# A change to a kernel

A Trainium2 kernel in raw Bass. Each change is traced through the code before it is run; then its result is given, and at the end why.

## The inputs

From the reference program:

~~~python
kernel_name = 'mk_sandwich_d2_jaxref_r8_4b14be'
~~~

The reference program's inputs, by name, type and shape:

~~~text
L0_attn_seq: float32 [2, 2048, 128]
L0_attn_norm_w: float32 [128]
L0_attn_w_qkv: float32 [128, 3072]
L0_attn_pm_k: float32 [16, 16, 64]
L0_attn_pm_v: float32 [16, 16, 64]
L0_attn_w_out: float32 [1024, 128]
L0_attn_b_out: float32 [128]
L0_ffn_g1: float32 [128]
L0_ffn_g2: float32 [128]
L0_ffn_Wq: float32 [128, 128]
L0_ffn_Wkc: float32 [32, 128]
L0_ffn_Wvc: float32 [32, 128]
L0_ffn_Wo: float32 [128, 128]
L0_ffn_Wr: float32 [8, 128]
L0_ffn_expert_bias: float32 [8]
L0_ffn_sW1: float32 [128, 128]
L0_ffn_sW2: float32 [128, 128]
L0_ffn_sW3: float32 [128, 128]
L0_ffn_eW1: float32 [8, 128, 128]
L0_ffn_eW2: float32 [8, 128, 128]
L0_ffn_eW3: float32 [8, 128, 128]
L1_attn_Wq: float32 [2, 128, 128]
L1_attn_Wk: float32 [128, 128]
L1_attn_Wv: float32 [128, 128]
L1_attn_Wo: float32 [128, 256]
L1_ffn_router_W: float32 [128, 8]
L1_ffn_router_b: float32 [8]
L1_ffn_ln_g: float32 [8, 128]
L1_ffn_ln_b: float32 [8, 128]
L1_ffn_W1: float32 [8, 128, 512]
L1_ffn_b1: float32 [8, 512]
L1_ffn_W2: float32 [8, 512, 128]
L1_ffn_b2: float32 [8, 128]
~~~

## The kernel

This version passes the check below. Parts that the changes do not touch are left out, as marked.

~~~python
import numpy as np
import concourse.bass as bass
import concourse.mybir as mybir
from contextlib import ExitStack
F32 = mybir.dt.float32
F32R = mybir.dt.float32r
BF16 = mybir.dt.bfloat16
U32 = mybir.dt.uint32
ALU = mybir.AluOpType
ACT = mybir.ActivationFunctionType
AXX = mybir.AxisListType.X
P = 128
D = 128
BATCH = 2
SEQ = 2048
TILES = BATCH * SEQ // P
BT = SEQ // P
BLK = 512
BPT = BLK // P
NBLK = BATCH * SEQ // BLK
BB = SEQ // BLK
class Mem:
    def __init__(self, nc, prefix):
        self.nc, self.prefix, self.ctx, self.sems = nc, "m" + prefix, ExitStack(), []
# ... lines 25 to 32 left out
    def sb(self, name, shape, dt=F32):
        return self.ctx.enter_context(self.nc.sbuf_tensor(self.prefix + name, shape, dt))
# ... lines 35 to 37 left out
    def sem(self, name):
        s = self.nc.alloc_semaphore(self.prefix + name)
        self.sems.append(s)
        return s
# ... lines 42 to 44 left out
def matmul_split(nc, out, lhs_hi, lhs_lo, rhs_hi, rhs_lo, start=True, stop=True):
    nc.tensor.matmul(out, lhs_hi, rhs_hi, start=start, stop=False)
    nc.tensor.matmul(out, lhs_lo, rhs_hi, start=False, stop=False)
    return nc.tensor.matmul(out, lhs_hi, rhs_lo, start=False, stop=stop)
# ... lines 49 to 55 left out
SUB = 256
ST = SUB // P
SSEG = SUB // SEG
NSUB = BATCH * SEQ // SUB
# ... lines 60 to 63 left out
GROUPS = [("q", 0), ("q", 1), ("k", 0), ("k", 1), ("q", 2), ("q", 3), ("k", 2), ("k", 3)]
# ... lines 65 to 71 stand in the diff
        wl = m.sb("wl", [P, 3 * 1024], F32R)
# ... lines 73 to 78 left out
        mean = m.sb("mean", [P, TILES, 2])
        xsc = m.sb("xsc", [P, TILES])
        eps = m.sb("eps", [P, TILES])
        with Mem(nc, "a0_") as t:
            raw = t.sb("raw", [P, 3 * 1024])
# ... lines 84 to 91 left out
            CS = 2 * CT + 2
            x_in = [t.sem(f"x_in{c}") for c in range(CH)]
            w_in = t.sem("w_in")
            pm_in = t.sem("pm_in")
            c_in = t.sem("c_in")
            scaled = t.sem("scaled")
# ... lines 98 to 106 left out
            with nc.Block() as block:
# ... lines 108 to 167 left out
                def _(act):
# ... lines 169 to 172 left out
                    for s in range(1, 2 * SSEG):
                        nc.scalar.activation(kt[:, s // SSEG, :, s % SSEG, :], kt[:, 0, :, 0, :],
                                             ACT.Copy).then_inc(pm_spread, 1)
                @block.tensor
                def _(pe):
                    pe.wait_ge(c_in, 16 * 7)
                    for half in range(2):
                        for k in range(4):
# ... lines 181 to 186 stand in the diff
        tr = m.sb("tr", [P, TRS, 2, 2, SUB])
        swp = m.sb("swp", [P, SWAPS, 2, SUB])
        qt = m.sb("qt", [P, 2, PAIRS, SUB])
        v = m.sb("v", [P, 3, ST, H0 * DH0])
        e = m.sb("e", [P, ST, H0, KEYS0])
        mx = m.sb("mx", [P, ST, H0])
# ... lines 193 to 206 left out
        zeroed = m.sem("zeroed")
        xn_ready = m.sem("xn_ready")
        xt_mm = m.sem("xt_mm")
# ... lines 210 to 230 left out
        y_fin = m.sem("y_fin")
# ... lines 232 to 246 left out
        def bank_released(eng, at):
# ... lines 248 to 253 left out
            if 0 <= n < NSUB:
                if i == FILLS:
                    eng.wait_ge(y_read, n * ST + s + 1)
                else:
                    eng.wait_ge(fill_copied, (n * ST + s) * FILLS + i + 1)
        def sub(n):
            return n if 0 <= n < NSUB else None
        steps = [(sub(n), sub(n - 1), sub(n - 2), sub(n + 1)) for n in range(NSUB + 2)]
# ... lines 262 to 267 stand in the diff
                    if G >= SWAPS:
# ... lines 269 to 271 left out
                for r in range(SWAPS):
                    sp.wait_ge(swapped[r], 32 * len(range(r, NSUB * NG, SWAPS)))
            @block.vector
            def _(dve):
                def norm(b):
                    if b > 0:
                        dve.wait_ge(xt_mm, b)
                    for s in range(ST):
                        tile = tile_of(b, s)
                        nc.vector.tensor_scalar(xn[:, s, :], X[:, tile, :], mean[:, tile, 0:1], xsc[:, tile:tile + 1],
                                                ALU.subtract, ALU.mult).then_inc(xn_ready, 1)
                def low(b):
                    dve.wait_ge(xth_ready, b + 1)
                    nc.vector.tensor_tensor(xtl[:, par(b), :], turned_bank(b), xth[:, par(b), :].bitcast(F32),
                                            ALU.subtract).then_inc(xtl_ready, 1)
# ... lines 287 to 325 left out
                def finish(a, s):
# ... lines 327 to 332 left out
                    nc.vector.tensor_tensor(xs, xs, y[:, s, :], ALU.add).then_inc(y_fin, 1)
                norm(0)
                low(0)
                for b, a, z, nxt in steps:
                    live, old, older = b is not None, a is not None, z is not None
# ... lines 338 to 343 stand in the diff
                        finish(z, 0)
                    if live:
                        rope(b, 0, 1, 2)
                    if old:
# ... lines 348 to 358 left out
                    if old:
                        maxes(a, 1, 1)
                    if live:
# ... lines 362 to 369 stand in the diff
                def add(b, *gs):
# ... lines 371 to 396 left out
                for b, a, z, nxt in steps:
                    live, old, older = b is not None, a is not None, z is not None
# ... lines 399 to 402 left out
                    if old:
                        normalise(a, 0)
                    if live:
# ... lines 406 to 415 stand in the diff
                    act.wait_ge(xt_mm, b + 1)
                    nc.scalar.activation(xth[:, par(b), :], turned_bank(b), ACT.Copy).then_inc(xth_ready, 1)
                def exps(a, s, j):
                    act.wait_ge(s_max, (a * ST + s) * QUADS + j + 1)
# ... lines 420 to 438 left out
                for b, a, z, nxt in steps:
                    live, old, older = b is not None, a is not None, z is not None
# ... lines 441 to 450 left out
                    if old:
# ... lines 452 to 454 left out
                    if old:
# ... lines 456 to 461 stand in the diff
                        exps(a, 1, 0)
# ... lines 463 to 466 left out
            def _(pe):
# ... lines 468 to 485 left out
                def project(b, i):
# ... lines 487 to 496 left out
                def scores(b, s, j):
# ... lines 498 to 502 left out
                    for hf in range(2):
                        for rg in range(2):
                            rows, half = slice(64 * rg, 64 * rg + 64), slice(64 * hf, 64 * hf + 64)
# ... lines 506 to 608 left out
class Stats:
    CHUNKS = 4
# ... lines 611 to 613 left out
        self.mean = m.sb("mean", [P, TILES, 2])
        self.rs = m.sb("rs", [P, 2, TILES])
        self.r, self.rr = self.rs[:, 0, :], self.rs[:, 1, :]
# ... lines 617 to 623 left out
def stats_vector(nc, dve, X, S, eps2, mid=None, chunks=range(4)):
# ... lines 625 to 627 left out
        at = 1 + c * S.chunk_steps
        tiles = slice(c * S.CT, (c + 1) * S.CT)
# ... lines 630 to 641 left out
def stats_pool(nc, pool, S, rows=slice(0, 2), chunks=range(4)):
    n = rows.stop - rows.start
    for c in chunks:
        tiles = slice(c * S.CT, (c + 1) * S.CT)
        pool.wait_ge(S.step, 1 + (c + 1) * S.chunk_steps)
        nc.gpsimd.tensor_tensor(S.rs[:, rows, tiles], S.ve[:, rows, tiles],
                                S.half[:, 0:n * S.CT].rearrange("p (a b) -> p a b", b=S.CT),
                                ALU.pow).then_inc(S.powed, 1)
HB = 4
DK = D // HB
QROWS = 3 * DK
SCALE_B = 1.0 / np.sqrt(np.float32(DK))
KT = SEQ // P
NCH = SEQ // BLK
NE = 8
UNITS = 2 * BB
P1 = 2 * BPT * NCH
RING = 6
UQ = 256
UT = UQ // P
# ... lines 662 to 670 left out
def mqa_attention(nc, dr, X, g, S, wq, wkv, ao, later, x2):
    m = Mem(nc, "b1_")
    with m:
        xn = m.sb("xn", [P, 2, BPT, D])
        xh = m.sb("xh", [P, SEQ], F32R)
# ... lines 676 to 681 stand in the diff
        ones = m.sb("ones", [P, DK])
        pt = m.sb("pt", [P, RING, HB, UQ])
        psum = m.sb("psum", [P, SUMS, HB, UQ])
        mxp = m.sb("mxp", [P, HB * UT, NCH])
        mt = m.sb("mt", [P, UT, HB * DK])
        ots = m.sb("ots", [P, 2, UQ])
        rd = m.sb("rd", [P, UT, HB])
        p1b = m.ps("p1b", 2)
        stb = m.ps("stb", 4)
        pvb = m.ps("pvb")
        misc = m.ps("misc")
        negm = misc[:, BLK - HB * UT:BLK].rearrange("p (h t) -> p h t", t=UT)
        r_done = m.sem("r_done")
# ... lines 695 to 700 stand in the diff
        xl_ready = m.sem("xl_ready")
        kv_mm = m.sem("kv_mm")
        k_hi = m.sem("k_hi")
        k_lo = m.sem("k_lo")
        vt_ready = m.sem("vt_ready")
        vt_mm = m.sem("vt_mm")
        v_ready = m.sem("v_ready")
# ... lines 708 to 711 left out
        p1_max = m.sem("p1_max")
# ... lines 713 to 724 left out
        post_mm = m.sem("post_mm")
# ... lines 726 to 735 stand in the diff
            if b == 0:
                return p1b[:, i % 2, :]
            return misc[:, :] if i % 2 == 0 else p1b[:, 0, :]
        def v_bank(b, i):
            if b == 0:
                return (misc if i % 2 == 0 else pvb)[:, 0:BPT * DK]
# ... lines 742 to 748 left out
        LATE = {0: (2, 2), 1: (2, 2), 2: (2, 2), 3: (3, 3), 4: (2, 2)}
# ... lines 750 to 758 left out
            return u + 1, (LATE if early(u - 1) else ALL)[g][half]
# ... lines 760 to 771 stand in the diff
                                                S.rr[:, tile:tile + 1], ALU.subtract, ALU.mult).then_inc(xn_ready, 1)
                def x_low(b, i):
                    dve.wait_ge(xh_ready, b * BB + i + 1)
                    cols = slice(i * BLK, (i + 1) * BLK)
                    nc.vector.tensor_tensor(xl[:, cols], turned_bank(b, i), xh[:, cols].bitcast(F32),
                                            ALU.subtract).then_inc(xl_ready, 1)
                def kv_read(b, i):
# ... lines 779 to 783 left out
                    nc.vector.tensor_copy(vt[QROWS:P, i % 2, :], kv_bank(b, i)[QROWS:P, :]).then_inc(vt_ready, 1)
                    dve.wait_ge(k_hi, n + 1)
                    nc.vector.tensor_tensor(ks[b][DK:2 * DK, cols], kv_bank(b, i)[DK:2 * DK, :],
                                            ks[b][DK:2 * DK, cols].bitcast(F32), ALU.subtract).then_inc(k_lo, 1)
                def v_read(b, i):
# ... lines 789 to 818 stand in the diff
                                            negate=True).then_inc(m_neg, 1)
                    dve.wait_ge(m_neg, V + 1)
                    nt = negm.rearrange("p h t -> p t h")
                    hi, lo = mt[:, :, 0:HB * DK:DK], mt[:, :, 1:HB * DK:DK]
                    nc.vector.tensor_copy(hi.bitcast(F32R), nt).then_inc(m_split, 1)
# ... lines 824 to 840 left out
                def between(b, u):
# ... lines 842 to 852 left out
                    if b == 0 and u == 7:
                        later.low(nc, dve, (2,))
                    if b == 1 and u in (1, 2):
                        later.low(nc, dve, (2 + u,))
                    if b == 1 and 3 <= u < 3 + NORMS:
                        dve.wait_ge(r_done, 2)
# ... lines 859 to 868 stand in the diff
                LAST = BATCH * UNITS
# ... lines 870 to 895 left out
            def _(act):
                def x_high(b, i):
                    act.wait_ge(xt_mm, b * BB + i + 1)
                    nc.scalar.activation(xh[:, i * BLK:(i + 1) * BLK], turned_bank(b, i), ACT.Copy).then_inc(xh_ready, 1)
                def k_high(b, i):
                    n = b * BB + i
                    act.wait_ge(kv_mm, n + 1)
# ... lines 903 to 927 stand in the diff
                    for h in (2, 3):
                        nc.scalar.activation(qs[V % 3][QROWS:QROWS + 2, h, :], misc[h * DK:h * DK + 2, 0:UQ],
                                             ACT.Copy).then_inc(m_row1, 1)
                def evacuate(U):
                    act.wait_ge(den_last, U + 1)
# ... lines 933 to 940 stand in the diff
                    if U > 0:
                        evacuate(U - 1)
                    for i in range(KT):
# ... lines 944 to 948 left out
                        nc.scalar.activation(pt[:, T % RING, :, :].rearrange("p (b h) q -> p b (h q)", b=2),
                                             stb[:, 2 * (i % 2):2 * (i % 2) + 2, :], ACT.Exp,
                                             scale=float(SCALE_B)).then_inc(exp_done, 1)
# ... lines 952 to 966 left out
                        if U in LOADS and i >= 2 * TURN + 3 and i < 2 * TURN + 5:
                            k_high(1, LOADS[U][i - 2 * TURN - 3])
                evacuate(U)
            @block.gpsimd
            def _(pool):
# ... lines 972 to 977 stand in the diff
                def between(U):
                    if U in (2, 3):
                        stats_pool(nc, pool, S, rows=slice(1, 2), chunks=(U,))
                    if U in (4, 5):
                        half = slice(BT * (U - 4), BT * (U - 3))
# ... lines 983 to 1002 left out
                        adds += b - a - 1
# ... lines 1004 to 1013 stand in the diff
                    n = b * BB + i
                    cols = slice(i * BLK, (i + 1) * BLK)
                    pe.wait_ge(xh_ready, n + 1)
                    pe.wait_ge(xl_ready, n + 1)
                    matmul_split(nc, kv_bank(b, i), wkv[0][:, :], wkv[1][:, :], xh[:, cols], xl[:, cols]).then_inc(kv_mm, 1)
                def turn_values(b, i):
                    n = b * BB + i
                    if b == 0 and i >= 2:
                        pe.wait_ge(v_ready, n - 1)
                    pe.wait_ge(vt_ready, n + 1)
                    for s in range(BPT):
# ... lines 1025 to 1056 stand in the diff
                            pe.wait_ge(k_lo, BB + LOADS[V - 2][1] + 1)
                        if V == UNITS:
                            pe.wait_ge(k_lo, 2 * BB)
                    if r == 1 and V - 2 in LOADS:
                        pe.wait_ge(v_ready, BB + LOADS[V - 2][1] + 1)
# ... lines 1062 to 1071 stand in the diff
                    for t in range(UT):
                        last = nc.tensor.transpose(misc[:, t * P:(t + 1) * P], mt[:, t, :], ident[:, :])
# ... lines 1074 to 1115 left out
                def post(U):
                    pe.wait_ge(pv_evac, U + 1)
                    for t in range(UT):
                        for k in range(2):
# ... lines 1120 to 1129 stand in the diff
                done = [0] * LAST
# ... lines 1131 to 1173 left out
HR = 4
# ... lines 1175 to 1187 left out
        w1, w2, wr, wo, ebias = w["w13"], w["w2"], w["wr"], w["wo"], w["ebias"]
# ... lines 1189 to 1198 left out
            r2 = t.sb("r2", [P, NBLK, BPT])
            xn = t.sb("xn", [P, 2, BPT, D])
# ... lines 1201 to 1212 left out
            xt_mm = t.sem("xt_mm")
# ... lines 1214 to 1239 left out
                    def high(n):
                        act.wait_ge(xt_mm, n + 1)
                        nc.scalar.activation(nh[:, cols(n)], tnb[:, n % 2, :], ACT.Copy).then_inc(xh_done, 1)
# ... lines 1243 to 1255 left out
                def _(pool):
                    for n in range(NBLK):
                        pool.wait_ge(var_done, n + 1)
                        nc.gpsimd.tensor_tensor(r2[:, n, :], sv[:, n, :], S.half[:, 0:BPT], ALU.pow).then_inc(powed, 1)
# ... lines 1260 to 1274 left out
                    def low(n):
                        dve.wait_ge(xh_done, n + 1)
                        nc.vector.tensor_tensor(nl[:, cols(n)], tnb[:, n % 2, :], nh[:, cols(n)].bitcast(F32),
                                                ALU.subtract).then_inc(xl_done, 1)
# ... lines 1279 to 1349 left out
        hh = m.sb("hh", [P, HR, BLK])
# ... lines 1351 to 1411 left out
                def high(i):
                    add_ready(act, i)
                    if i >= HR:
                        act.wait_ge(down_mm, i - HR + 1)
                    nc.scalar.activation(h_hi[:, i % HR, :], hh[:, i % HR, :], ACT.Copy).then_inc(hi_done, 1)
# ... lines 1417 to 1466 left out
                def low(i):
                    dve.wait_ge(hi_done, i + 1)
                    nc.vector.tensor_tensor(h_lo[:, i % HR, :], hh[:, i % HR, :], h_hi[:, i % HR, :].bitcast(F32),
                                            ALU.subtract).then_inc(lo_done, 1)
# ... lines 1471 to 1545 left out
    def __init__(self, m, by_rows=False):
# ... lines 1547 to 1594 left out
class Router:
# ... lines 1596 to 1616 left out
    def weights(self, nc, act, h):
        T = self.of(h)
        act.wait_ge(self.step, h * self.steps + BT + 6)
        nc.scalar.activation(self.ex[:, T], self.df[:, T], ACT.Exp).then_inc(self.exps, 1)
# ... lines 1621 to 1643 left out
    def gates(self, nc, dve, h):
        T, step, iota = self.of(h), self.step, self.g["iota"]
# ... lines 1646 to 1655 left out
        for k, dst in ((0, gate), (1, oh)):
            nc.vector.tensor_tensor(dst[:, T, :], iota[:, None, :].to_broadcast([P, BT, NE]),
                                    idf[:, T, k:k + 1].to_broadcast([P, BT, NE]), ALU.is_equal).then_inc(step, 1)
            dve.wait_ge(step, c + 5 + 2 * k)
            nc.vector.tensor_tensor(dst[:, T, :], dst[:, T, :], wt[:, k, T, None].to_broadcast([P, BT, NE]),
                                    ALU.mult).then_inc(step, 1)
# ... lines 1662 to 1690 stand in the diff
        self.hi2 = m.sem("later_hi2")
        self.lo = m.sem("later_lo")
        n = 2 * (NE + 1) * D // self.PIECES
        w13 = [x[:, :, :, :].rearrange("p k e f -> p (k e f)") for x in w["w13"]]
# ... lines 1695 to 1700 stand in the diff
            nc.vector.tensor_scalar(self.parts[k][0], self.parts[k][0], self.g12[:, 1:2], None, ALU.mult).then_inc(self.scaled, 1)
    def high(self, nc, act, k):
        act.wait_ge(self.scaled, k + 1)
        nc.scalar.activation(self.parts[k][1], self.parts[k][0], ACT.Copy).then_inc(self.hi, 1)
    def low(self, nc, dve, parts):
        for k in parts:
            dve.wait_ge(self.hi, k + 1)
            nc.vector.tensor_tensor(self.parts[k][2], self.parts[k][0], self.parts[k][1].bitcast(F32),
                                    ALU.subtract).then_inc(self.lo, 1)
    def half(self, k):
        return slice(0, NE // 2) if k == 0 else slice(NE // 2, NE + 1)
    def high2(self, nc, act, k):
        act.wait_ge(self.in_, 16 * 6)
        nc.scalar.activation(self.w["w2"][0][:, self.half(k), :], self.r2[:, self.half(k), :], ACT.Copy).then_inc(self.hi2, 1)
    def low2(self, nc, pool, k):
# ... lines 1716 to 1756 stand in the diff
SENDS = (14, 17)
def causal_attention(nc, dr, X, g, W, LF):
    with Mem(nc, "c_") as m:
        NW = 2 * (1 + HC)
# ... lines 1761 to 1763 left out
        wo = m.sb("wo", [P, HC, D])
        mask = m.sb("mask", [P, P], BF16)
        room = W.room
        at = [k * BLK for k in (0, 2 * BB, 2 * BB + 2, 2 * BB + 4, 2 * BB + 8, 2 * BB + 10)]
        cs = room[:, at[0]:at[1]].rearrange("p (i two c) -> p i two c", two=2, c=BLK)
        xn = room[:, at[1]:at[2]].rearrange("p (i s d) -> p i s d", i=2, d=D)
# ... lines 1770 to 1772 left out
        with Mem(nc, "c0_") as t:
            S = Stats(m, t, g)
            raw = t.sb("raw", [P, NW, D])
            w_in = t.sem("w_in")
            c_in = t.sem("c_in")
            rot = t.sem("rot")
            hi = t.sem("hi")
            lo = t.sem("lo")
            with nc.Block() as block:
                @block.sync
                def _(sp):
                    sp.dma_start(raw[:, 0::2, :], dr["c_wkq"]).then_inc(w_in, 16)
                    for dst, src in ((wv[:, :], "c_wv"), (wo[:, :, :], "c_wo"), (mask[:, :], "mask1"),
                                     (cs[:, :, :, :], "cs1")):
                        sp.dma_start(dst, dr[src]).then_inc(c_in, 16)
                    sp.wait_ge(c_in, 16 * 4)
                @block.vector
                def _(dve):
                    def weights():
                        dve.wait_ge(w_in, 16)
                        for k in range(0, NW, 2):
                            src = raw[:, k, :].rearrange("p (n two) -> p n two", two=2)
                            dst = raw[:, k + 1, :].rearrange("p (n two) -> p n two", two=2)
# ... lines 1796 to 1802 left out
                def _(pool):
                    W.zero(nc)
                    LF.zero(nc)
                    stats_pool(nc, pool, S, rows=slice(0, 1))
                @block.scalar
                def _(act):
                    act.wait_ge(rot, NW)
                    nc.scalar.activation(wh[:, :, :], raw[:, :, :], ACT.Copy).then_inc(hi, 1)
# ... lines 1811 to 1831 left out
        xn_ready = m.sem("xn_ready")
        xt_mm = m.sem("xt_mm")
        x_copied = m.sem("x_copied")
        xl_ready = m.sem("xl_ready")
# ... lines 1836 to 1855 left out
        chunks = [(r + BPT) // BPT for r in range(KT)]
        first = [HC * sum(chunks[:r]) for r in range(KT + 1)]
        NC = first[KT]
        pairs = [(r + 2) // 2 for r in range(KT)]
# ... lines 1860 to 1884 left out
            def _(sp):
                W.tables(sp, dr)
                W.wait(sp)
# ... lines 1888 to 1951 left out
                def low(b, i):
                    dve.wait_ge(x_copied, (b * BB + i) * 2 + 2)
                    nc.vector.tensor_tensor(xl[:, i % 2, :], tb[:, i % 2, :], xh[:, i % 2, :].bitcast(F32),
                                            ALU.subtract).then_inc(xl_ready, 1)
# ... lines 1956 to 1995 left out
                def maxima(b, r, todo):
                    for h, c in todo:
                        chunk_max(b, r, h, c)
                        if c == chunks[r] - 1:
                            bias(b, r, h)
# ... lines 2001 to 2058 left out
                def load(b):
                    for q in range(NR):
                        pool.wait_ge(rope_mul, b * NR + q + 1)
                        if q >= 2:
                            pool.wait_ge(rope_lo, b * NR + q - 1)
                        nc.gpsimd.tensor_tensor(rp[:, q % 2, :], tr[:, q % 2, 0, :], tr[:, q % 2, 1, :], ALU.add)\
                            .then_inc(rope_add, 1)
# ... lines 2066 to 2156 left out
                def turn_in(b, i):
                    for s in range(BPT):
                        pe.wait_ge(xn_ready, (b * BB + i) * BPT + s + 1)
                        last = nc.tensor.transpose(tb[:, i % 2, s * P:(s + 1) * P], xn[:, i % 2, s, :], ident[:, :])
                    last.then_inc(xt_mm, 1)
# ... lines 2162 to 2280 left out
ORDER = list(range(TILES))
# ... lines 2282 to 2284 left out
CHUNKS = ((0, 8), (8, 16), (16, 20), (20, 28), (28, 32))
STEPS_AT = [1 + sum(2 * (b - a) + 3 for a, b in CHUNKS[:c]) for c in range(len(CHUNKS) + 1)]
# ... lines 2287 to 2295 left out
LATE = ITEMS - FIRST
# ... lines 2297 to 2299 left out
V_G = V_B2 + 1
V_B = V_G + 1
WRING = 5
XRING = 13
# ... lines 2304 to 2334 left out
        for dst, src in ((self.wr[:, :], "d_wr"), (self.rbias[:, :], "d_rbias"), (self.tri[:, :], "d_tri"), (self.ones[:, :], "d_ones"),
                         (self.table[:, :], "d_table"), (self.ids[:, :, :], "d_ids")):
# ... lines 2337 to 2366 left out
        self.X, self.W, self.g = X, W, g
        self.S = Stats(m, m, g)
# ... lines 2369 to 2387 left out
        self.zeroed = m.sem("zeroed")
# ... lines 2389 to 2405 left out
        S = self.S
# ... lines 2407 to 2409 left out
        S = self.S
        at, n = STEPS_AT[c], CHUNKS[c][1] - CHUNKS[c][0]
        tiles = slice(*CHUNKS[c])
# ... lines 2413 to 2421 left out
        S = self.S
        n = CHUNKS[c][1] - CHUNKS[c][0]
        tiles = slice(*CHUNKS[c])
# ... lines 2425 to 2433 left out
        S, inv, nbias = self.S, self.inv, self.nbias
        a, b, powers = PARTS[part]
        tiles = slice(a, b)
# ... lines 2437 to 2449 left out
        S = self.S
# ... lines 2451 to 2590 left out
        table, S = W.table, F.S
# ... lines 2592 to 2605 left out
        at = m.sb("at", [P, LATE, 2 * NE])
        which = m.sb("which", [P, LATE])
# ... lines 2608 to 2631 left out
        zeroed = m.sem("zeroed")
# ... lines 2633 to 2636 left out
        xt_mm = m.sem("xt_mm")
# ... lines 2638 to 2660 left out
                def weights(j):
                    if j >= WRING:
                        sp.wait_ge(yt_done, j - WRING + 1)
                    expert = nc.values_load(slot_u[0:1, 0, j:j + 1], engines=[mybir.EngineType.SP], min_val=0, max_val=NE - 1,
                                            skip_runtime_bounds_check_because="the table's entries count eight sums at most and wrap")
                    sp.dma_start(wslot[:, j % WRING, None, :], dr["d_weights"][:, bass.ds(expert, 1), :]).then_inc(ws_in[j % WRING], 16)
# ... lines 2667 to 3028 left out
def host_layout(a):
# ... lines 3030 to 3048 left out
    for h in range(H0):
        rows = slice((h % 2) * DH0, (h % 2 + 1) * DH0)
# ... lines 3051 to 3054 left out
    wq, wkc, wvc = a["L0_ffn_Wq"].T, a["L0_ffn_Wkc"].T, a["L0_ffn_Wvc"].T
# ... lines 3056 to 3080 left out
    for at, name in ((V_B2, "b2"), (V_G, "ln_g"), (V_B, "ln_b")):
# ... lines 3082 to 3086 left out
def build_program(nc, dr, out):
    with Mem(nc, "g_") as gm:
# ... lines 3089 to 3096 stand in the diff
            causal_attention(nc, dr, X, g, W, F)
            ffn_layer1(nc, dr, X, g, W, F, out)
def kernel(**inputs):
# ... lines 3100 to 3103 left out
    dr = {k: nc.dram_tensor(k, v.shape, mybir.dt.from_np(v.dtype), kind="ExternalInput").ap()
          for k, v in arrays.items()}
    out = nc.dram_tensor("out", (BATCH * SEQ, D), F32, kind="ExternalOutput").ap()
    dr["d_xs"] = nc.dram_tensor("d_xs", ((BLOCKS + 1) * RS, RW), F32, kind="Internal").ap()
    dr["d_ret"] = nc.dram_tensor("d_ret", (TRASH + 2 * TILES * P, D), F32, kind="Internal").ap()
    dr["b_gates"] = nc.dram_tensor("b_gates", (NBLK, NE, BLK), F32, kind="Internal").ap()
# ... lines 3110 to 3112 left out
~~~

## The check

Each version is built for the chip and then run in the instruction-level simulator with its race detector on. The run must end, and the outputs must be finite and agree with the reference within bounds. A version can fail by a data race, a semaphore race, a deadlock, NaN or inf, wrong values, a read of memory that it has not written, or a refusal by the build. The simulator fills memory that was never written with NaN and refuses most reads of bytes that still belong to an earlier tile.

## Change 1, to the kernel above

~~~diff
--- before.py
+++ after.py
@@ -65,7 +65,7 @@
 NG = len(GROUPS)
 SWAPS = 3
 TRS = 3
-def local_attention(nc, dr, X, g):
+def local_attention(nc, dr, X, g, B):
     m = Mem(nc, "a_")
     with m:
         wh = m.sb("wh", [P, 3 * 1024], F32R)
@@ -181,6 +181,8 @@
                             last = nc.tensor.matmul(pp[:, half, 0:D], pmvT[:, 4 * half + k, :],
                                                     wout[:, 4 * half + k, :], start=(k == 0), stop=(k == 3))
                     last.then_inc(pm_mm, 1)
+        rq = m.sb("rq", [P, HB * QROWS])
+        rkv = m.sb("rkv", [P, P])
         xn = m.sb("xn", [P, ST, D])
         xth = m.sb("xth", [P, 2, SUB], F32R)
         xtl = m.sb("xtl", [P, 2, SUB], F32R)
@@ -262,6 +264,7 @@
         with nc.Block() as block:
             @block.sync
             def _(sp):
+                B.load(sp, dr, rq, rkv)
                 for G in range(NSUB * NG):
                     r = G % SWAPS
                     sp.wait_ge(rope_mul, 2 * G + 1)
@@ -338,6 +341,10 @@
                     if old:
                         maxes(a, 0, 0)
                         maxes(a, 0, 1)
+                    if a == NSUB - 1:
+                        dve.wait_ge(y_fin, 2 * ST * (NSUB // 2))
+                        stats_vector(nc, dve, X, B.S, 1e-6, None, (0,))
+                        B.scale(nc, dve, rq, rkv)
                     if nxt is not None:
                         norm(nxt)
                     if older:
@@ -362,8 +369,14 @@
                         rope(b, 5, 6, 7)
                     if older:
                         finish(z, 1)
+                    if a == NSUB - 1:
+                        B.low(nc, dve, rq, rkv)
                     if old:
                         softmax_back(a, 1)
+                    if a == NSUB - 1:
+                        dve.wait_ge(y_fin, 2 * ST * (NSUB - 1))
+                        stats_vector(nc, dve, X, B.S, 1e-6, None, (1,))
+                    if old:
                         out_read(a, 0)
             @block.gpsimd
             def _(pool):
@@ -406,10 +419,14 @@
                         add(b, 3)
                     if older:
                         power(z, 1)
+                    if a == NSUB - 1:
+                        stats_pool(nc, pool, B.S, rows=slice(1, 2), chunks=(0,))
                     if live:
                         add(b, 4, 5, 6, 7)
                     if old:
                         normalise(a, 1)
+                    if a == NSUB - 1:
+                        stats_pool(nc, pool, B.S, rows=slice(1, 2), chunks=(1,))
             @block.scalar
             def _(act):
                 def high(b):
@@ -456,6 +473,8 @@
                         exps(a, 0, 1)
                     if older:
                         evacuate(z, 1, 5, 6)
+                    if a == NSUB - 1:
+                        B.high(nc, act, rq, rkv)
                     if nxt is not None:
                         high(nxt)
                     if old:
@@ -676,6 +695,7 @@
         xl = m.sb("xl", [P, SEQ], F32R)
         ks = [m.sb(f"ks{b}", [QROWS + 2, SEQ], F32R) for b in range(BATCH)]
         nbias = m.sb("nbias", [P, BT])
+        nfirst = m.sb("nfirst", [P, 2 * BPT])
         qs = [m.sb(f"qs{w}", [QROWS + 2, HB, UQ], F32R) for w in range(3)]
         vt = m.sb("vt", [P, 2, BLK])
         v1 = [m.sb(f"v1{b}", [P, KT, DK]) for b in range(BATCH)]
@@ -695,6 +715,8 @@
         normed = m.sem("normed")
         zeroed = m.sem("zeroed")
         shifted = m.sem("shifted")
+        shifted_first = m.sem("shifted_first")
+        xn_later = m.sem("xn_later")
         xn_ready = m.sem("xn_ready")
         xt_mm = m.sem("xt_mm")
         xh_ready = m.sem("xh_ready")
@@ -726,10 +748,16 @@
         rd_done = m.sem("rd_done")
         post_done = m.sem("post_done")
         PAIRS_OF_TILES = KT // 2
-        def pass_bank(r):
+        def pass_bank(V, r):
+            if V == 0:
+                return stb[:, r % 4, :]
             return misc[:, :] if r % 3 == 2 else p1b[:, r % 3, :]
-        def q_bank(hh):
-            return p1b[:, hh, :]
+        def pass_of(V, r):
+            if V == 0:
+                return r % (HB * UT), r // (HB * UT)
+            return r // NCH, r % NCH
+        def q_bank(V, hh):
+            return stb[:, hh, :] if V == 0 else p1b[:, hh, :]
         def turned_bank(b, i):
             return stb[:, i, :] if b == 0 else p1b[:, i % 2, :]
         def kv_bank(b, i):
@@ -760,12 +788,13 @@
         def early(u):
             return 0 <= u and u + 2 < BATCH * UNITS and u not in LOADS
         with nc.Block() as block:
+            @block.sync
+            def _(sp):
+                later.load(sp, dr, g)
             @block.vector
             def _(dve):
                 def norm(b, i):
                     n = b * BB + i
-                    if i >= 2:
-                        dve.wait_ge(xt_mm, n - 1)
                     for s in range(BPT):
                         tile = n * BPT + s
                         nc.vector.tensor_scalar(xn[:, i % 2, s, :], X[:, tile, :], S.mean[:, tile, 0:1],
@@ -789,30 +818,41 @@
                     dve.wait_ge(vt_mm, b * BB + i + 1)
                     nc.vector.tensor_copy(v1[b][:, i * BPT:(i + 1) * BPT, :],
                                           v_bank(b, i).rearrange("p (a b) -> p a b", b=DK)).then_inc(v_ready, 1)
-                def load(b):
-                    norm(b, 0)
-                    norm(b, 1)
-                    x_low(b, 0)
-                    for i in range(BB):
-                        if i + 2 < BB:
-                            norm(b, i + 2)
-                        if i + 1 < BB:
-                            x_low(b, i + 1)
-                        kv_read(b, i)
-                        if i > 0:
-                            v_read(b, i - 1)
-                    v_read(b, BB - 1)
+                def shift_first():
+                    tiles = slice(2 * BPT, 4 * BPT)
+                    nc.vector.scalar_tensor_tensor(nfirst[:, :], S.mean[:, tiles, 0], -1.0, S.rr[:, tiles], ALU.mult,
+                                                   ALU.mult).then_inc(shifted_first, 1)
+                def load_first():
+                    norm(0, 0)
+                    shift_first()
+                    norm(0, 1)
+                    x_low(0, 0)
+                    x_low(0, 1)
+                    kv_read(0, 0)
+                    q_low(0)
+                    kv_read(0, 1)
+                    x_low(0, 2)
+                    x_low(0, 3)
+                    kv_read(0, 2)
+                    v_read(0, 0)
+                    maxima(0, 0, 4)
+                    kv_read(0, 3)
+                    v_read(0, 1)
+                    maxima(0, 4, 8)
+                    v_read(0, 2)
+                    v_read(0, 3)
+                    maxima(0, 8, P1)
                 def q_low(V):
                     for hp in range(2):
                         dst = qs[V % 3][2 * DK:3 * DK, 2 * hp:2 * hp + 2, :]
                         dve.wait_ge(q_hi, V * 2 + hp + 1)
-                        nc.vector.tensor_tensor(dst, q_bank(hp)[2 * DK:3 * DK, :].rearrange("p (h q) -> p h q", h=2),
+                        nc.vector.tensor_tensor(dst, q_bank(V, hp)[2 * DK:3 * DK, :].rearrange("p (h q) -> p h q", h=2),
                                                 dst.bitcast(F32), ALU.subtract).then_inc(q_lo, 1)
                 def maxima(V, first, end):
                     for r in range(first, end):
                         dve.wait_ge(p1_mm, V * P1 + r + 1)
-                        nc.vector.tensor_reduce(mxp[:, r // NCH, r % NCH:r % NCH + 1], pass_bank(r), AXX,
-                                                ALU.max).then_inc(p1_max, 1)
+                        ht, c = pass_of(V, r)
+                        nc.vector.tensor_reduce(mxp[:, ht, c:c + 1], pass_bank(V, r), AXX, ALU.max).then_inc(p1_max, 1)
                 def top(V):
                     dve.wait_ge(p1_max, V * P1 + P1)
                     nc.vector.tensor_reduce(misc[:, BLK - HB * UT:BLK], mxp[:, :, :], AXX, ALU.max,
@@ -859,10 +899,8 @@
                         for tile in range((u - 3) * TILES // NORMS, (u - 2) * TILES // NORMS):
                             nc.vector.tensor_scalar(x2[:, tile, :], X[:, tile, :], S.mean[:, tile, 0:1], S.r[:, tile:tile + 1],
                                                     ALU.subtract, ALU.mult).then_inc(normed, 1)
-                load(0)
+                load_first()
                 dve.wait_ge(zeroed, 4)
-                q_low(0)
-                maxima(0, 0, P1)
                 top(0)
                 max_row(0)
                 q_low(1)
@@ -903,25 +941,38 @@
                     act.wait_ge(vt_ready, n + 1)
                     nc.scalar.activation(ks[b][0:QROWS, i * BLK:(i + 1) * BLK], kv_bank(b, i)[0:QROWS, :],
                                          ACT.Copy).then_inc(k_hi, 1)
+                def norm_first(i):
+                    act.wait_ge(shifted_first, 1)
+                    act.wait_ge(xt_mm, i - 1)
+                    for s in range(BPT):
+                        tile = i * BPT + s
+                        at = tile - 2 * BPT
+                        nc.scalar.activation(xn[:, i % 2, s, :], X[:, tile, :], ACT.Identity, bias=nfirst[:, at:at + 1],
+                                             scale=S.rr[:, tile:tile + 1]).then_inc(xn_later, 1)
                 def norm(i, s):
                     act.wait_ge(shifted, 1)
                     if i >= 2:
                         act.wait_ge(xt_mm, BB + i - 1)
                     tile = i * BPT + s
                     nc.scalar.activation(xn[:, i % 2, s, :], X[:, BT + tile, :], ACT.Identity, bias=nbias[:, tile:tile + 1],
-                                         scale=S.rr[:, BT + tile:BT + tile + 1]).then_inc(xn_ready, 1)
-                def load(b):
-                    x_high(b, 0)
-                    x_high(b, 1)
-                    for i in range(BB):
-                        if i + 2 < BB:
-                            x_high(b, i + 2)
-                        k_high(b, i)
+                                         scale=S.rr[:, BT + tile:BT + tile + 1]).then_inc(xn_later, 1)
+                def load_first():
+                    x_high(0, 0)
+                    norm_first(2)
+                    x_high(0, 1)
+                    norm_first(3)
+                    k_high(0, 0)
+                    x_high(0, 2)
+                    q_high(0)
+                    k_high(0, 1)
+                    x_high(0, 3)
+                    k_high(0, 2)
+                    k_high(0, 3)
                 def q_high(V):
                     for hp in range(2):
                         act.wait_ge(q_mm, V * 2 + hp + 1)
                         nc.scalar.activation(qs[V % 3][0:QROWS, 2 * hp:2 * hp + 2, :],
-                                             q_bank(hp)[0:QROWS, :].rearrange("p (h q) -> p h q", h=2),
+                                             q_bank(V, hp)[0:QROWS, :].rearrange("p (h q) -> p h q", h=2),
                                              ACT.Copy).then_inc(q_hi, 1)
                 def max_row(V):
                     act.wait_ge(mt_mm, V + 1)
@@ -933,8 +984,7 @@
                     if U > 0:
                         act.wait_ge(post_mm, U)
                     nc.scalar.activation(ots[:, :, :], pvb[:, :].rearrange("p (k q) -> p k q", k=2), ACT.Copy).then_inc(pv_evac, 1)
-                load(0)
-                q_high(0)
+                load_first()
                 max_row(0)
                 q_high(1)
                 for U in range(BATCH * UNITS):
@@ -972,6 +1022,7 @@
                 nc.gpsimd.memset(ones[:, :], 1.0).then_inc(zeroed, 1)
                 nc.gpsimd.memset(mt[:, :, :], 0.0).then_inc(zeroed, 1)
                 pool.wait_ge(zeroed, 2)
+                pool.wait_ge(xn_ready, 2 * BPT)
                 for b in range(BATCH):
                     nc.gpsimd.memset(ks[b][QROWS:QROWS + 2, :].bitcast(F32), 1.0).then_inc(zeroed, 1)
                 pool.wait_ge(zeroed, 4)
@@ -1004,10 +1055,12 @@
             @block.tensor
             def _(pe):
                 ident = g["ident"]
-                pe.wait_ge(zeroed, 4)
                 def turn_in(b, i):
                     for s in range(BPT):
-                        pe.wait_ge(xn_ready, (b * BB + i) * BPT + s + 1)
+                        if b == 0 and i < 2:
+                            pe.wait_ge(xn_ready, i * BPT + s + 1)
+                        else:
+                            pe.wait_ge(xn_later, (b * BB + i - 2) * BPT + s + 1)
                         last = nc.tensor.transpose(turned_bank(b, i)[:, s * P:(s + 1) * P], xn[:, i % 2, s, :], ident[:, :])
                     last.then_inc(xt_mm, 1)
                 def keys_values(b, i):
@@ -1025,32 +1078,50 @@
                         last = nc.tensor.transpose(v_bank(b, i)[:, s * DK:(s + 1) * DK], vt[QROWS:P, i % 2, s * P:(s + 1) * P],
                                                    ident[QROWS:P, QROWS:P])
                     last.then_inc(vt_mm, 1)
-                def load(b):
-                    turn_in(b, 0)
-                    turn_in(b, 1)
-                    for i in range(BB):
-                        if i + 2 < BB:
-                            turn_in(b, i + 2)
-                        if i >= 2:
-                            pe.wait_ge(k_lo, b * BB + i - 1)
-                        keys_values(b, i)
-                        if i > 0:
-                            turn_values(b, i - 1)
-                    turn_values(b, BB - 1)
-                    pe.wait_ge(k_lo, (b + 1) * BB)
-                    pe.wait_ge(v_ready, (b + 1) * BB)
+                def load_first():
+                    turn_in(0, 0)
+                    turn_in(0, 1)
+                    turn_in(0, 2)
+                    keys_values(0, 0)
+                    project(0)
+                    keys_values(0, 1)
+                    turn_in(0, 3)
+                    turn_values(0, 0)
+                    pe.wait_ge(k_lo, 1)
+                    keys_values(0, 2)
+                    for r in range(4):
+                        first_pass(0, r)
+                    turn_values(0, 1)
+                    pe.wait_ge(k_lo, 2)
+                    keys_values(0, 3)
+                    for r in range(4, 8):
+                        first_pass(0, r)
+                    turn_values(0, 2)
+                    turn_values(0, 3)
+                    for r in range(8, P1):
+                        first_pass(0, r)
+                    pe.wait_ge(v_ready, BB)
+                    pe.wait_ge(zeroed, 4)
                 def project(V):
                     n = block_of(V)
                     cols = slice(n * UQ, (n + 1) * UQ)
                     if V > 0:
                         pe.wait_ge(p1_max, V * P1)
+                    else:
+                        pe.wait_ge(xl_ready, 2)
                     for hp in range(2):
                         for hh in range(2):
                             h = 2 * hp + hh
-                            last = matmul_split(nc, q_bank(hp)[0:QROWS, hh * UQ:(hh + 1) * UQ], wq[0][:, h, :], wq[1][:, h, :],
+                            last = matmul_split(nc, q_bank(V, hp)[0:QROWS, hh * UQ:(hh + 1) * UQ], wq[0][:, h, :], wq[1][:, h, :],
                                                 xh[:, cols], xl[:, cols])
                         last.then_inc(q_mm, 1)
                 def first_pass(V, r):
+                    ht, c = pass_of(V, r)
+                    if V == 0:
+                        if r in (2, 3):
+                            pe.wait_ge(xl_ready, r + 1)
+                        if r % (HB * UT) == 0:
+                            pe.wait_ge(k_lo, c + 1)
                     if r == 0:
                         pe.wait_ge(q_lo, V * 2 + 2)
                         if V - 2 in LOADS:
@@ -1062,10 +1133,12 @@
                     if r == 2 and V > 0:
                         pe.wait_ge(m_row0, 2 * V)
                         pe.wait_ge(m_row1, 2 * V)
-                    if r >= 3:
+                    if V == 0 and r >= 4:
+                        pe.wait_ge(p1_max, r - 3)
+                    if V > 0 and r >= 3:
                         pe.wait_ge(p1_max, V * P1 + r - 2)
-                    h, t, c = r // (UT * NCH), (r // NCH) % UT, r % NCH
-                    nc.tensor.matmul(pass_bank(r), qs[V % 3][0:QROWS, h, t * P:(t + 1) * P],
+                    h, t = divmod(ht, UT)
+                    nc.tensor.matmul(pass_bank(V, r), qs[V % 3][0:QROWS, h, t * P:(t + 1) * P],
                                      ks[V // UNITS][0:QROWS, c * BLK:(c + 1) * BLK], start=True, stop=True).then_inc(p1_mm, 1)
                 def max_rows(V):
                     pe.wait_ge(m_split, V * 2 + 2)
@@ -1120,10 +1193,7 @@
                             last = nc.tensor.transpose(pvb[:, (2 * t + k) * P:(2 * t + k + 1) * P],
                                                        ots[:, k, t * P:(t + 1) * P], ident[:, :])
                     last.then_inc(post_mm, 1)
-                load(0)
-                project(0)
-                for r in range(P1):
-                    first_pass(0, r)
+                load_first()
                 max_rows(0)
                 project(1)
                 LAST = BATCH * UNITS
@@ -1662,29 +1732,53 @@
         dve.wait_ge(step, c + 8)
         nc.vector.tensor_tensor(gate[:, T, :], gate[:, T, :], oh[:, T, :], ALU.add).then_inc(step, 1)
         dve.wait_ge(step, c + 9)
-def ffn_layer0(nc, dr, X, g):
+def ffn_layer0(nc, dr, X, g, B):
     with Mem(nc, "b_") as m:
         ao = m.sb("ao", [P, TILES, D])
         x2 = m.sb("x2", [P, TILES, D])
-        wq = [m.sb(f"wq{k}", [P, HB, QROWS], F32R) for k in range(2)]
-        wkv = [m.sb(f"wkv{k}", [P, P], F32R) for k in range(2)]
         w = {"w13": [m.sb(f"w13{k}", [P, 2, NE + 1, D], F32R) for k in range(2)],
              "wr": [m.sb(f"wr{k}", [P, P], F32R) for k in range(2)],
              "w2": [m.sb(f"w2{k}", [P, NE + 1, D], F32R) for k in range(2)], "wo": m.sb("wo", [P, D]), "ebias": m.sb("ebias", [P, NE])}
-        S = Stats(m, m, g)
+        S = B.S
         with Mem(nc, "bw_") as raw:
-            later = LaterWeights(raw, w)
-            attention_weights(nc, dr, X, g, S, later, w, wq, wkv)
-            mqa_attention(nc, dr, X, g, S, wq, wkv, ao, later, x2)
+            later = LaterWeights(raw, w, B.g12)
+            mqa_attention(nc, dr, X, g, S, B.wq, B.wkv, ao, later, x2)
         ffn_mixture(nc, dr, X, g, S, w, ao, x2)
+class SharedKeyWeights:
+    def __init__(self, m, g):
+        self.wq = [m.sb(f"wq{k}", [P, HB, QROWS], F32R) for k in range(2)]
+        self.wkv = [m.sb(f"wkv{k}", [P, P], F32R) for k in range(2)]
+        self.g12 = m.sb("g12", [P, 2])
+        self.S = Stats(m, m, g)
+        self.w_in = m.sem("bw_in")
+        self.scaled = m.sem("bw_scaled")
+        self.hi = m.sem("bw_hi")
+        self.lo = m.sem("bw_lo")
+    def flat(self, k):
+        return self.wq[k][:, :, :].rearrange("p h q -> p (h q)")
+    def load(self, sp, dr, rq, rkv):
+        for dst, src in ((rq[:, :], "b_wq"), (rkv[:, :], "b_wkv"), (self.g12[:, :], "b_g12")):
+            sp.dma_start(dst, dr[src]).then_inc(self.w_in, 16)
+    def scale(self, nc, dve, rq, rkv):
+        dve.wait_ge(self.w_in, 16 * 3)
+        for raw in (rq, rkv):
+            nc.vector.tensor_scalar(raw[:, :], raw[:, :], self.g12[:, 0:1], None, ALU.mult).then_inc(self.scaled, 1)
+    def high(self, nc, act, rq, rkv):
+        for k, (raw, dst) in enumerate(((rq, self.flat(0)), (rkv, self.wkv[0][:, :]))):
+            act.wait_ge(self.scaled, k + 1)
+            nc.scalar.activation(dst, raw[:, :], ACT.Copy).then_inc(self.hi, 1)
+    def low(self, nc, dve, rq, rkv):
+        pairs = ((rq, self.flat(0), self.flat(1)), (rkv, self.wkv[0][:, :], self.wkv[1][:, :]))
+        for k, (raw, hi, lo) in enumerate(pairs):
+            dve.wait_ge(self.hi, k + 1)
+            nc.vector.tensor_tensor(lo, raw[:, :], hi.bitcast(F32), ALU.subtract).then_inc(self.lo, 1)
 class LaterWeights:
     PIECES = 4
-    def __init__(self, m, w):
-        self.w = w
+    def __init__(self, m, w, g12):
+        self.w, self.g12 = w, g12
         self.rr = m.sb("rr", [P, P])
         self.r13 = m.sb("r13", [P, 2 * (NE + 1) * D])
         self.r2 = m.sb("r2", [P, NE + 1, D])
-        self.g12 = m.sb("g12", [P, 2])
         self.in_ = m.sem("later_in")
         self.scaled = m.sem("later_scaled")
         self.hi = m.sem("later_hi")
@@ -1695,6 +1789,10 @@
         self.parts = [(self.rr[:, :], w["wr"][0][:, :], w["wr"][1][:, :])]
         self.parts += [(self.r13[:, k * n:(k + 1) * n], w13[0][:, k * n:(k + 1) * n], w13[1][:, k * n:(k + 1) * n])
                        for k in range(self.PIECES)]
+    def load(self, sp, dr, g):
+        for dst, src in ((self.rr[:, :], "b_wr"), (self.r13[:, :], "b_w13"), (self.r2[:, :, :], "b_w2"),
+                         (self.w["wo"][:, :], "b_wo"), (self.w["ebias"][:, :], "b_ebias"), (g["iota"][:, :], "iota")):
+            sp.dma_start(dst, dr[src]).then_inc(self.in_, 16)
     def scale(self, nc, dve, parts):
         dve.wait_ge(self.in_, 16 * 6)
         for k in parts:
@@ -1716,41 +1814,6 @@
         pool.wait_ge(self.hi2, k + 1)
         nc.gpsimd.tensor_tensor(self.w["w2"][1][:, self.half(k), :], self.r2[:, self.half(k), :],
                                 self.w["w2"][0][:, self.half(k), :].bitcast(F32), ALU.subtract).then_inc(self.lo, 1)
-def attention_weights(nc, dr, X, g, S, later, w, wq, wkv):
-        with Mem(nc, "b0_") as t:
-            rq = t.sb("rq", [P, HB * QROWS])
-            rkv = t.sb("rkv", [P, P])
-            w_in = t.sem("w_in")
-            scaled = t.sem("scaled")
-            hi = t.sem("hi")
-            lo = t.sem("lo")
-            sets = [(rq[:, :], [x[:, :, :].rearrange("p h q -> p (h q)") for x in wq]), (rkv[:, :], [x[:, :] for x in wkv])]
-            with nc.Block() as block:
-                @block.sync
-                def _(sp):
-                    for dst, src in ((rq[:, :], "b_wq"), (rkv[:, :], "b_wkv"), (later.g12[:, :], "b_g12")):
-                        sp.dma_start(dst, dr[src]).then_inc(w_in, 16)
-                    for dst, src in ((later.rr[:, :], "b_wr"), (later.r13[:, :], "b_w13"), (later.r2[:, :, :], "b_w2"),
-                                     (w["wo"][:, :], "b_wo"), (w["ebias"][:, :], "b_ebias"), (g["iota"][:, :], "iota")):
-                        sp.dma_start(dst, dr[src]).then_inc(later.in_, 16)
-                @block.vector
-                def _(dve):
-                    def weights():
-                        dve.wait_ge(w_in, 16 * 3)
-                        for raw, _ in sets:
-                            nc.vector.tensor_scalar(raw, raw, later.g12[:, 0:1], None, ALU.mult).then_inc(scaled, 1)
-                    stats_vector(nc, dve, X, S, 1e-6, weights, range(2))
-                    for k, (raw, dst) in enumerate(sets):
-                        dve.wait_ge(hi, k + 1)
-                        nc.vector.tensor_tensor(dst[1], raw, dst[0].bitcast(F32), ALU.subtract).then_inc(lo, 1)
-                @block.gpsimd
-                def _(pool):
-                    stats_pool(nc, pool, S, rows=slice(1, 2), chunks=range(2))
-                @block.scalar
-                def _(act):
-                    for k, (raw, dst) in enumerate(sets):
-                        act.wait_ge(scaled, k + 1)
-                        nc.scalar.activation(dst[0], raw, ACT.Copy).then_inc(hi, 1)
 HC = 2
 SCALE_C = float(D) ** -0.5
 FRONT_AT = 3
@@ -3089,8 +3152,9 @@
         X = gm.sb("X", [P, TILES, D])
         g = {"ident": gm.sb("ident", [P, P]), "identb": gm.sb("identb", [P, P], BF16), "iota": gm.sb("iota", [P, NE]),
              "passed_dve": gm.sem("passed_dve"), "passed_pe": gm.sem("passed_pe")}
-        local_attention(nc, dr, X, g)
-        ffn_layer0(nc, dr, X, g)
+        B = SharedKeyWeights(gm, g)
+        local_attention(nc, dr, X, g, B)
+        ffn_layer0(nc, dr, X, g, B)
         with Mem(nc, "w_") as wm:
             W = LastWeights(wm)
             F = LastFront(wm, X, g, W)
~~~

### Trace

1. Hunks in order.
- `local_attention` gains `B` and SBUF `rq` [128,384], `rkv` [128,128].
- SP issues `B.load`: three DMAs on `bw_in`.
- DVE, when `a == NSUB - 1`: stats chunk 0, `B.scale`, `B.low`, stats chunk 1. Pool: the two matching `stats_pool` calls. ACT: `B.high`.
- `mqa_attention` gains `nfirst` [128,8], `shifted_first`, `xn_later`; `pass_bank`, `pass_of` and `q_bank` depend on V, with V=0 in `stb`.
- SP issues `later.load` in the mqa block.
- Start-up order is rewritten as `load_first` on DVE, ACT and PE. The pool gets a wait on `xn_ready`; the PE `zeroed` wait moves.
- `first_pass` gets new waits. `attention_weights` and its block go. `SharedKeyWeights` lives in `gm`.

2. When does `a == NSUB - 1` hold? NSUB = 4096/256 = 16. `steps` has n=0..17; n=16 gives b=None, a=15, z=14, nxt=None; n=17 gives a=None. Each added piece runs once per engine.

3. Can the `y_fin` waits be met? The first is 2*2*8 = 32, ahead of `finish(z, 0)`, with z=0..13 finished: 28 calls. The second is 2*2*15 = 60, after z=14: 30 calls. With two increments per call the counts are 56 and 60, so both pass; with one they would be 28 and 30 and DVE would hang. The printed call ends in `.then_inc(y_fin, 1)`; the rest of `finish` is left out. Six lines precede it, and it updates `xs` in place, which suggests an earlier counted step. The second threshold is exactly the count of two increments through z=14. Open, but no contradiction is printed.

4. Which X tiles do the stats need? Chunk 0 takes tiles 0..7 and chunk 1 tiles 8..15. `tile_of` is left out. In plain order these are subs 0..7, below 32/4 = 8. If batches interleave, chunk 0 is subs 0,2,4,6 and chunk 1 subs 8..14, covered by 32 and 60. Both layouts are covered, and only sub 15 writes X afterwards.

5. Cross-engine cycle at n=16? ACT `B.high` waits for `scaled` 1, 2; DVE increments them before `finish(z, 0)`, behind `w_in` 48, from DMAs that wait for nothing. DVE `B.low` waits for `hi`, which ACT raises before `exps(a, 1, 0)`; DVE needs those exps only in `softmax_back(a, 1)`, later. Pool chunk 0 waits for `1 + chunk_steps`, raised before `finish(z, 0)`. Pool chunk 1 is last after `normalise(a, 1)`, and DVE stats 1 follows `softmax_back(a, 1)`. No printed wait runs backwards.

6. Step counts of `stats_vector` in separate calls: `at = 1 + c * S.chunk_steps` starts chunk 1 where chunk 0 ended. The initial increment is among lines left out; the pool already calls chunk `(U,)` alone for 2 and 3, so single chunks are an existing form. `mid=None` is the default.

7. Are `wq`, `wkv` and `S.rr` ordered before mqa? `wq`, `wkv` and chunks 0 and 1 of `S.rr` are written in the local Block, and mqa opens another Block after it. `rq`, `rkv` are read only inside local. `HB` and `QROWS` are module names defined before the call. `g12` is loaded under `w_in` 48.

8. `later.load`: six DMAs raise `later_in` to 96. The readers `scale` and `high2` wait for 16*6; `low2` waits for `hi2`. `wo`, `ebias`, `iota` are used in the mixture, after the Block. All six completions are required, so mixed engine increments cannot satisfy it early.

9. `nfirst`: tiles 8..15, value -mean*rr; `at = tile - 8` runs 0..7. ACT computes X*rr + nfirst, the same as (X-mean)*rr. ACT waits for `shifted_first` 1. Slot reuse: `norm_first(2)` writes xn slot 0 after `xt_mm` 1; `norm_first(3)` slot 1 after `xt_mm` 2. DVE norm runs only for i=0,1, so its removed wait guarded nothing left. In batch 1, norm(0) reuses slot 0 after ACT's `x_high(0,2)` waited for `xt_mm` 3, and slot 1 after `x_high(0,3)` waited for 4.

10. `xn_later` counts: i=2 gives (2-2)*4+s+1 = 1..4; i=3 gives 5..8. Batch 1, i=0: (4-2)*4+1 = 9, first ACT norm increment. i=3 ends at 24 = 8+16. Pool waits for `xn_ready` 8, exactly the two DVE norms.

11. Run of `load_first`. PE T0,T1 need norms 0,1. ACT x_high0, norm_first2, x_high1, norm_first3; PE T2 then passes. DVE x_low0, x_low1; PE KV0, project(0) with `xl_ready` 2, KV1. DVE kv_read0 raises `vt_ready` 1; ACT k_high0; DVE finishes `k_lo` 1. ACT x_high2 has T2, then q_high0; DVE q_low(0); kv_read1 with k_high1. PE T3 has `xn_later` 8; ACT x_high3; DVE x_low2, x_low3. PE TV0 needs `vt_ready` 1, KV2 needs `k_lo` 1 and `xl_ready` 3. DVE kv_read2 has vt slot 0 free through TV0. PE passes 0..3; DVE v_read0, maxima 0..3. PE TV1, KV3 (`k_lo` 2); DVE kv_read3, v_read1. PE 4..7 need `p1_max` 1..4; TV2 needs `v_ready` 1, TV3 needs 2. Then pass 8 needs `k_lo` 2 and `p1_max` 5; pass 24 needs `k_lo` 4, and pass 31 `p1_max` 28. DVE v_read2, v_read3 precede maxima 8; TV2 and TV3 precede pass 8 on PE. Everything drains.

12. PSUM reuse on that run. `stb[0]`,`stb[1]` go from turned to q after `xl_ready` 2, and each x_low waits for its x_high, so ACT has also read. From q to pass: `q_lo` 2 at r=0. `stb[2]`,`stb[3]`: `xl_ready` 3 and 4. Afterwards `r - 3` frees bank r%4: r=4 needs one maximum. `p1b[0]` for KV2: `k_lo` 1; `p1b[1]` for KV3: `k_lo` 2; ACT and DVE alternate through `vt_ready` and `k_hi`. `misc` for TV2 needs v_ready 1, `pvb` for TV3 needs 2. The Trainium skill's PSUM page wants any two engines kept apart per bank and quadrant; these waits do so.

13. Does leaving `stb` full of pass results break the first scores? PE's `project(1)` waits for `p1_max` 32 and comes first. `project(1)` writes `p1b`, whose KV2 and KV3 contents were read by `k_lo` 4. `max_rows(0)` writes `misc` after `v_ready` 4 and `m_split` 2. `first_pass(1, 2)` keeps its m_row waits.

14. Index map: V=0 ht=r%8, c=r//8, 32 trips fill 8x4 once. V>0: r//4, r%4, and divmod(ht,2) equals the old h,t. `block_of` is left out; project(0) needs its columns inside the first 1024, natural for unit 0.

15. `zeroed`: rows 96..97 of `ks` and `mt` are first needed in max rows and scores; PE waits for 4 at the end of `load_first`, DVE before `top(0)`. Passes read only rows 0..95.

16. Space: `gm` keeps 3072+1024+8 bytes plus small stats through the last layers; local gains about 2 KiB besides. The total cannot be formed from the printed lines.

17. Weighing: no printed line fails. The riskiest new access is the V=0 passes in `stb`, closed by `q_lo`, `xl_ready` r+1 and `p1_max` r-3. What remains is the unseen `finish` count and space. A pass is expected.

Verdict before the run: it passes the check (chance of passing: 84 in 100).

### Result

The version passed the check.

## Why change 1 passed

A near version failed with a semaphore race:

~~~text
SemaphoreRace: Activation (I-9926) increments semaphore 118:mb1_xn_ready from 8 to 9 and is not ordered after PE (I-11690)'s wait for it >= 5, which can be met by DVE (I-8437) (incremented it to 5) and also by this update: on hardware the wait may pass after either.
~~~

From that version to this one:

~~~diff
--- before.py
+++ after.py
@@ -717,4 +717,5 @@
         shifted = m.sem("shifted")
         shifted_first = m.sem("shifted_first")
+        xn_later = m.sem("xn_later")
         xn_ready = m.sem("xn_ready")
         xt_mm = m.sem("xt_mm")
@@ -948,5 +949,5 @@
                         at = tile - 2 * BPT
                         nc.scalar.activation(xn[:, i % 2, s, :], X[:, tile, :], ACT.Identity, bias=nfirst[:, at:at + 1],
-                                             scale=S.rr[:, tile:tile + 1]).then_inc(xn_ready, 1)
+                                             scale=S.rr[:, tile:tile + 1]).then_inc(xn_later, 1)
                 def norm(i, s):
                     act.wait_ge(shifted, 1)
@@ -955,5 +956,5 @@
                     tile = i * BPT + s
                     nc.scalar.activation(xn[:, i % 2, s, :], X[:, BT + tile, :], ACT.Identity, bias=nbias[:, tile:tile + 1],
-                                         scale=S.rr[:, BT + tile:BT + tile + 1]).then_inc(xn_ready, 1)
+                                         scale=S.rr[:, BT + tile:BT + tile + 1]).then_inc(xn_later, 1)
                 def load_first():
                     x_high(0, 0)
@@ -1057,5 +1058,8 @@
                 def turn_in(b, i):
                     for s in range(BPT):
-                        pe.wait_ge(xn_ready, (b * BB + i) * BPT + s + 1)
+                        if b == 0 and i < 2:
+                            pe.wait_ge(xn_ready, i * BPT + s + 1)
+                        else:
+                            pe.wait_ge(xn_later, (b * BB + i - 2) * BPT + s + 1)
                         last = nc.tensor.transpose(turned_bank(b, i)[:, s * P:(s + 1) * P], xn[:, i % 2, s, :], ident[:, :])
                     last.then_inc(xt_mm, 1)
~~~

The easiest place to break is the handover of `xn` to PE, because two engines now fill it in batch 0. DVE writes blocks 0 and 1 (`norm(0, 0)`, `norm(0, 1)`, with `shift_first()`, which writes `nfirst`, between them); ACT writes blocks 2 and 3 in `norm_first`.

In the near version both incremented `xn_ready`. ACT's `norm_first(2)` waits for `shifted_first` 1 and `xt_mm` 1. The latter proves only that PE passed its waits for 1 to 4. DVE may still be at 4, so ACT's increment could meet PE's wait for 5 while `xn[:, 1, 0, :]` is unwritten. That is the message's pair: DVE's increment to 5, and ACT's update, seen in the run as 8 to 9.

Here `norm_first` and ACT's `norm` both end in `.then_inc(xn_later, 1)`. `turn_in` waits on `xn_ready` only under `if b == 0 and i < 2`, for 1 to 8. Otherwise it waits on `xn_later` for `(b * BB + i - 2) * BPT + s + 1`, from 1 to 24, matching ACT's 8 plus 16 increments. Each wait then has one engine's increments behind it.

The deciding rule, that a wait must not be reachable by a different, unordered increment, comes from the message. A chip run of either version: not run.

The trace in hindsight. The forecast was right. Steps 9 to 11 carry most of it: reuse of the `xn` slots, `xn_later` 1 to 8, 9 to 24, and the start-up order. Step 10 matches the counts, `xn_ready` 8 being "exactly the two DVE norms", but never asks what a shared semaphore would allow; step 17 ranks the `stb` passes as riskiest instead. Step 3 rested on the unseen part of `finish`, step 4 on `tile_of`, step 6 on the initial stats increment, step 14 on `block_of`. The pass settles that the `y_fin` wait for 32 is met, which one increment per call (28) would not do, and that the space sufficed.

To carry over. When part of a producer's work moves to a second engine, check for each consumer wait whether the new engine's increment could arrive while the first engine's is outstanding. A wait proving an earlier block was consumed says nothing of the next block, unless the consumer had passed its wait for that next block before it signalled.
